# A change to a kernel

A Trainium2 kernel in Tile. Each change is traced through the code before it is run; then its result is given, and at the end why.

## The inputs

The reference program's inputs, by name, type and shape:

~~~text
L0_attn_x: float32 [8, 512, 128]
L0_attn_wavelengths: float32 [128]
L0_attn_phase_bias: float32 [128]
L0_attn_Wq: float32 [128, 128]
L0_attn_bq: float32 [128]
L0_attn_Wk: float32 [128, 128]
L0_attn_bk: float32 [128]
L0_attn_Wv: float32 [128, 128]
L0_attn_bv: float32 [128]
L0_attn_Wo: float32 [128, 128]
L0_attn_bo: float32 [128]
L0_ffn_gate_w: float32 [8, 128]
L0_ffn_expert_w: float32 [8, 128, 128]
L1_attn_W_in: float32 [128, 512]
L1_attn_K_conv: float32 [4, 1, 256]
L1_attn_b_conv: float32 [256]
L1_attn_W_x: float32 [128, 96]
L1_attn_W_dt: float32 [64, 256]
L1_attn_b_dt: float32 [256]
L1_attn_A_log: float32 [256, 16]
L1_attn_D: float32 [256]
L1_attn_W_out: float32 [256, 128]
L1_attn_b_out: float32 [128]
L1_ffn_sim_matrix: float32 [128, 16]
L1_ffn_gates: float32 [16]
L1_ffn_q_proj: float32 [16, 128, 64]
L1_ffn_k_proj: float32 [16, 128, 64]
L1_ffn_v_proj: float32 [16, 128, 64]
L1_ffn_o_proj: float32 [16, 64, 128]
~~~

## The kernel

This version passes the check below. Parts that the changes do not touch are left out, as marked.

~~~python
import math
from contextlib import ExitStack
import concourse.bass as bass
import concourse.tile as tile
from concourse import mybir
from concourse._compat import with_exitstack
from concourse.masks import make_identity
F32 = mybir.dt.float32
FR = mybir.dt.float32r
BF = mybir.dt.bfloat16
I32 = mybir.dt.int32
AF = mybir.ActivationFunctionType
ALU = mybir.AluOpType
AX = mybir.AxisListType
P = 128
EPS = 1e-5
EXP_LN = "natural_log_exp_and_others"
ROUND = 12582912.0
TWO_PI = 2.0 * math.pi
HALF_DOWN = 0.49999997
MOE_ACT = (1, 3, 5, 7)
QKV_ACT = (1, 3, 5, 7)
PART_BUFS, HS_BUFS, DA_BUFS = 3, 3, 3
LN_BUFS = dict(xn=1, xnT=1, xp=2)
GROUPS = ((0, 1, 2, 3), (4, 5, 6, 7))
WAVE, PHASE, BQ, BK, BV, BCONV, DSKIP, ALOG, NCOLS = 0, 1, 2, 3, 4, 5, 7, 9, 41
BO, BOUT, GATES, WAVER, BDT, KCONV, NROWS = 0, 128, 256, 272, 400, 656, 1680
# ... lines 28 to 45 left out
):
    nc = tc.nc
    B, S, C = x_in.shape
    J = S // P
    NE0 = gate_w.shape[1]
    NE1 = sim_w.shape[1]
    HD1 = 64
    W3 = 3 * HD1
    NH = 2
    NS = 16
    DTR = 64
    const = ctx.enter_context(tc.tile_pool(name="const", bufs=1))
    small = ctx.enter_context(tc.tile_pool(name="small", bufs=2))
    dram = ctx.enter_context(tc.tile_pool(name="dram", bufs=2, space=bass.MemoryType.DRAM))
    f32 = lambda ap: ap.bitcast(F32)
    since, fence = [], [None]
    def behind(i, name):
        tc.add_manual_dep(
            i.ins,
            name,
            mybir.DependencyInfo(mybir.DependencyClass.NoSync, mybir.DependencyReason.DATA),
            reason="table order",
        )
    def act(*args, **kwargs):
        i = nc.scalar.activation(*args, **kwargs)
        if fence[0] is not None:
            behind(i, fence[0])
        since.append(i.ins.name)
    def other_table(calls):
        for args, kwargs in calls:
            i = nc.scalar.activation(*args, **kwargs)
            for name in since:
                behind(i, name)
            since[:] = [i.ins.name]
        keep_exp_ln()
    def keep_exp_ln():
        i = nc.scalar.preload_act_table_set(EXP_LN)
        for name in since:
            behind(i, name)
        since[:] = []
        fence[0] = i.ins.name
    def weave(parts):
        steps = []
        for i, (start, end, n, gen) in enumerate(parts):
            steps += [(start + (end - start) * k / n, i, gen) for k in range(n)]
        for _, _, gen in sorted(steps, key=lambda v: v[:2]):
            next(gen)
        for _, _, _, gen in parts:
            for _ in gen:
                raise AssertionError("a step too many")
    xs = [const.tile([P, J, C], F32, tag=f"x{b}", name=f"x{b}") for b in range(B)]
    def load_x(b):
        nc.sync.dma_start(xs[b], x_in[b].rearrange("(j p) c -> p j c", p=P))
    def load(pool, name, src, tag=None):
        t = pool.tile(list(src.shape), F32, tag=tag or name, name=name)
        nc.sync.dma_start(t, src)
        return t
# ... lines 103 to 105 left out
    ident = const.tile([P, P], F32, tag="ident", name="ident")
    make_identity(nc, ident)
    ident_bf = const.tile([P, P], BF, tag="ident_bf", name="ident_bf")
    nc.vector.tensor_copy(ident_bf, ident)
    ones = const.tile([P, P], F32, tag="ones", name="ones")
    nc.gpsimd.memset(ones, 1.0)
    half_pi = const.tile([P, 1], F32, tag="half_pi", name="half_pi")
    nc.gpsimd.memset(half_pi, math.pi / 2)
    mask = const.tile([P, P], BF, tag="mask", name="mask")
# ... lines 115 to 118 left out
    rank_i = small.tile([P, NE1], I32, tag="rank_i", name="rank_i", bufs=1)
    nc.gpsimd.iota(rank_i, pattern=[[-1, NE1]], base=NE1, channel_multiplier=0)
    rank = const.tile([P, NE1], F32, tag="rank", name="rank")
    nc.vector.tensor_copy(rank, rank_i)
    def split_into(hi, lo, src):
        nc.scalar.copy(hi, src)
        nc.vector.tensor_sub(lo, src, f32(hi))
    def parts_of(pool, shape, name):
        return [pool.tile(shape, FR, tag=f"{name}_{i}", name=f"{name}_{i}") for i in ("hi", "lo")]
    def split(pool, src, name):
        both = parts_of(pool, list(src.shape), name)
        split_into(*both, src)
        return both
    def product3(out, lhs, rhs, first=True, final=True):
        for k, (a, b) in enumerate(((0, 0), (0, 1), (1, 0))):
            nc.tensor.matmul(out, lhsT=lhs[a], rhs=rhs[b], start=first and k == 0, stop=final and k == 2)
    def rsqrt(v, name, up=0):
        n = v.shape[1]
        y = small.tile([P, n], F32, tag=f"rs_y{n}", name=f"y_{name}")
        a = small.tile([P, n], F32, tag=f"rs_a{n}", name=f"a_{name}")
        act(a, v, AF.Ln, scale=float(2.0 ** (2 * up)))
        act(y, a, AF.Exp, scale=-0.5)
        if up:
            nc.vector.tensor_scalar_mul(y, y, float(2.0**up))
        nc.vector.tensor_mul(a, v, y)
        nc.vector.scalar_tensor_tensor(a, a, -0.5, y, ALU.mult, ALU.mult)
        nc.vector.scalar_tensor_tensor(y, a, 1.5, y, ALU.add, ALU.mult)
        return y
    def ln_scales(g, name):
        n = len(g) * J
        tile_of = lambda tag, *more: small.tile([P, n, *more], F32, tag=f"{tag}{n}", name=f"{tag}_{name}")
# ... lines 150 to 165 left out
    def normed(lnp, b, i, scales, name, pt):
        x, (rstd, off, _) = xs[b], scales
        xn = lnp.tile([P, J, C], F32, tag="xn", name=f"xn_{name}", bufs=LN_BUFS["xn"])
# ... lines 169 to 179 left out
    def normed_whole(lnp, psum, b, i, scales, name, kind=""):
        pt = psum("tr", [P, S], f"ptx_{name}")
        normed(lnp, b, i, scales, name, pt)
        xnT = lnp.tile([P, S], F32, tag=f"xnT{kind}", name=f"xnT_{name}", bufs=LN_BUFS[f"xnT{kind}"])
        nc.scalar.copy(xnT, pt)
        return xnT
    def halves_of(lnp, xnT, name, kind=""):
        xp = [lnp.tile([P, S], FR, tag=f"x{i}{kind}", name=f"x{i}_{name}", bufs=LN_BUFS[f"xp{kind}"]) for i in "hl"]
        nc.scalar.copy(xp[0], xnT)
        nc.gpsimd.tensor_sub(xp[1], xnT, f32(xp[0]))
        return xp
    def tok(parts, j):
        return [t[:, j * P : (j + 1) * P] for t in parts]
    def bc(v, n):
        return v.unsqueeze(2).to_broadcast([P, v.shape[1], n])
    def gate_tile(tag, r, n, name):
        return small.tile([P, r, NE1], F32, tag=f"{tag}_{r}", name=f"{tag}_{name}", bufs=1)[:, :, :n]
    def first_max(lg, name):
        _, r, n = lg.shape
        m = small.tile([P, r], F32, tag=f"{name[:2]}m{r}", name=f"m_{name}", bufs=2)
        nc.vector.tensor_reduce(m, lg, AX.X, ALU.max)
        oh = gate_tile(f"{name[:2]}oh", r, n, name)
        nc.vector.tensor_tensor(oh, lg, bc(m, n), ALU.is_equal)
        rk = rank[:, NE1 - n :].unsqueeze(1).to_broadcast([P, r, n])
        nc.vector.tensor_mul(oh, oh, rk)
        top = small.tile([P, r], F32, tag=f"top_r{r}", name=f"r_{name}", bufs=2)
        nc.vector.tensor_reduce(top, oh, AX.X, ALU.max)
        nc.vector.tensor_tensor(oh, rk, bc(top, n), ALU.is_equal)
        return m, oh
    def top2(lg, name):
        m1, oh1 = first_max(lg, f"t1{name}")
        rest = gate_tile("rest", lg.shape[1], lg.shape[2], name)
        nc.vector.scalar_tensor_tensor(rest, oh1, -1e30, lg, ALU.mult, ALU.add)
        m2, oh2 = first_max(rest, f"t2{name}")
        return m1, oh1, m2, oh2
    MOE_STEPS = 1 + 2 * J + 1
    def moe_gates(pool, psum, g, name, held):
        scales = ln_scales(g, name)
        yield
        r = len(g) * J
        lg = gate_tile("lg", r, NE0, name)
        xnTs = []
        for i, b in enumerate(g):
            xnT = normed_whole(pool, psum, b, i, scales, f"{name}{b}")
            pl = psum("tr", [P, J, NE0], f"pl_{name}{b}")
            for j in range(J):
                nc.tensor.matmul(pl[:, j, :], lhsT=xnT[:, j * P : (j + 1) * P], rhs=gw, start=True, stop=True)
            nc.scalar.copy(lg[:, i * J : (i + 1) * J, :], pl)
            xnTs.append(xnT)
            yield
        m1, oh1, m2, oh2 = top2(lg, name)
        e = small.tile([P, r], F32, tag=f"moe_e{r}", name=f"e_{name}")
        nc.vector.tensor_sub(e, m2, m1)
        act(e, e, AF.Exp)
        s = small.tile([P, r], F32, tag=f"moe_r{r}", name=f"s_{name}")
        nc.vector.tensor_scalar(s, e, 1.0, 2.0, ALU.add, ALU.mult)
        nc.vector.reciprocal(s, s)
        nc.vector.tensor_mul(e, e, s)
        nc.vector.tensor_mul(oh1, oh1, bc(s, NE0))
        nc.vector.tensor_mul(oh2, oh2, bc(e, NE0))
        w = small.tile([P, r, NE0], F32, tag=f"moe_w{r}", name=f"w_{name}", bufs=2)
        nc.vector.tensor_add(w, oh1, oh2)
        for i, b in enumerate(g):
            held[name[:2], b] = xnTs[i], w[:, i * J : (i + 1) * J, :]
        yield
    def moe(pool, psum, b, name, held):
        x = xs[b]
        xnT, w = held.pop((name[:2], b))
        xp = halves_of(pool, xnT, name)
        yield
        sums = {}
        half = NE0 // 2
        for h in range(2):
            for j in range(J):
# ... lines 254 to 257 left out
                for i in range(half):
                    k = h * half + i
                    if k in MOE_ACT:
                        if k not in sums:
                            sums[k] = pool.tile(
# ... lines 263 to 275 left out
    PHASE_STEPS = 5 + 2 * J
    def scales_of(g, name, held):
        scales = ln_scales(g, name)
        for i, b in enumerate(g):
            held[name[:2], b] = i, scales
        yield
    def phase_attention(pool, psum, b, held):
        xnT = normed_whole(pool, psum, b, *held.pop(("pa", b)), f"pa{b}", "a")
        xp = halves_of(pool, xnT, f"pa{b}", "a")
        yield
        angles = []
        for i in range(2):
            pq = psum("mm", [P, S], f"pq_{b}_{i}")
            product3(pq, [t[:, i, :] for t in wqk], xp)
            turn = pool.tile([P, S], F32, tag="turn", name=f"turn_{b}_{i}")
            nc.scalar.activation(turn, pq, AF.Identity, bias=shift[:, i : i + 1])
            n = pool.tile([P, S], F32, tag="whole", name=f"n_{b}_{i}", bufs=1)
            nc.vector.tensor_scalar(n, turn, ROUND, ROUND, ALU.add, ALU.subtract)
            f = pool.tile([P, S], F32, tag="frac", name=f"f_{b}_{i}", bufs=2)
            nc.vector.tensor_sub(f, turn, n)
            nc.vector.tensor_scalar(f, f, HALF_DOWN, -HALF_DOWN, ALU.min, ALU.max)
            a = pool.tile([P, S], F32, tag="absf", name=f"a_{b}_{i}", bufs=2)
# ... lines 298 to 303 left out
        vo = pool.tile([P, J, C + 1], F32, tag="vo", name=f"vo_{b}")
# ... lines 305 to 307 left out
        hi = pool.tile([P, 4, S], FR, tag="trig_hi", name=f"trig_hi_{b}")
        lo = pool.tile([P, 4, S], FR, tag="trig_lo", name=f"trig_lo_{b}")
# ... lines 310 to 321 left out
        eT = pool.tile([P, J, S], F32, tag="eT", name=f"eT_{b}")
        for j in range(J):
            pc = psum("mm", [P, S], f"pc_{b}_{j}")
            for i in range(2):
                product3(
# ... lines 327 to 331 left out
                )
            act(eT[:, j, :], pc, AF.Exp, scale=1.0 / math.sqrt(P))
            yield
        for q in range(J):
            pz = psum("acc", [P, C + 1], f"pz_{b}_{q}")
            for j in range(J):
                nc.tensor.matmul(
                    pz, lhsT=eT[:, j, q * P : (q + 1) * P], rhs=vo[:, j, :], start=j == 0, stop=j == J - 1
                )
            r = small.tile([P, 1], F32, tag="pa_r", name=f"par_{b}_{q}")
            nc.vector.reciprocal(r, pz[:, C : C + 1])
            nc.vector.scalar_tensor_tensor(xs[b][:, q, :], pz[:, :C], r, xs[b][:, q, :], ALU.mult, ALU.add)
            yield
    QKV_STEPS = 1 + NE1 // 2 * 2 + 1
    ATT_STEPS = 1 + 2 * J + NE1 // 2 + 1
    def expert_gates(pool, psum, g, name, held):
        scales = ln_scales(g, name)
        rstd, _, cv = scales
        r = len(g) * J
        ss = small.tile([P, r], F32, tag=f"ea_ss{r}", name=f"ss_{name}")
        nc.vector.tensor_mul(ss, rstd, rstd)
        nc.vector.tensor_mul(ss, ss, cv)
        nc.vector.tensor_scalar_max(ss, ss, 1e-24)
        rn = rsqrt(ss, f"ea_{name}", up=20)
        yield
        lg = gate_tile("lg", r, NE1, name)
        xnTs = []
        for i, b in enumerate(g):
            rows = slice(i * J, (i + 1) * J)
            xnT = normed_whole(pool, psum, b, i, scales, f"{name}{b}")
            pl = psum("tr", [P, J, NE1], f"pl_{name}{b}")
            for j in range(J):
                nc.tensor.matmul(pl[:, j, :], lhsT=xnT[:, j * P : (j + 1) * P], rhs=simn, start=True, stop=True)
            nc.vector.tensor_mul(lg[:, rows, :], pl, bc(rn[:, rows], NE1))
            xnTs.append(xnT)
            yield
        nc.vector.tensor_sub(lg, lg, sg.unsqueeze(1).to_broadcast([P, r, NE1]))
        m1, oh1, _, oh2 = top2(lg, name)
        gm = small.tile([P, r], F32, tag=f"gm{r}", name=f"gm_{name}")
        nc.vector.tensor_scalar_max(gm, m1, 0.0)
        off = small.tile([P, r], F32, tag=f"off{r}", name=f"off_{name}")
        nc.vector.tensor_scalar(off, m1, 0.0, None, ALU.is_le)
        nc.vector.tensor_add(oh1, oh1, oh2)
        nc.vector.tensor_mul(oh1, oh1, bc(off, NE1))
        nc.vector.scalar_tensor_tensor(oh1, lg, 0.0, oh1, ALU.is_gt, ALU.add)
        rw = small.tile([P, r, NE1], F32, tag=f"rw{r}", name=f"rw_{name}", bufs=2)
        nc.vector.scalar_tensor_tensor(rw, lg, 0.0, bc(gm, NE1), ALU.max, ALU.subtract)
        act(rw, rw, AF.Exp)
        nc.vector.tensor_mul(rw, rw, oh1)
        rs = small.tile([P, r], F32, tag=f"rs{r}", name=f"rs_{name}")
        nc.vector.tensor_reduce(rs, rw, AX.X, ALU.add)
        nc.vector.reciprocal(rs, rs)
        nc.vector.tensor_mul(rw, rw, bc(rs, NE1))
        yield
        n = len(g)
        rw2 = pool.tile([P, J, n, 2, NE1], F32, tag="xn", name=f"rw2_{name}", bufs=LN_BUFS["xn"])
        of_batch = lambda k: rw2[:, :, :, k, :].rearrange("p j i e -> p i j e")
        rw4 = rw.rearrange("p (i j) e -> p i j e", j=J)
        nc.vector.tensor_copy(of_batch(0).bitcast(FR), rw4)
        nc.vector.tensor_sub(of_batch(1), rw4, of_batch(0))
        prw = psum("tr", [n * 2 * NE1, S], f"prw_{name}")
        for j in range(J):
            nc.tensor.transpose(
                prw[:, j * P : (j + 1) * P], rw2[:, j].rearrange("p i k e -> p (i k e)"), ident
            )
        rwT = pool.tile([n * 2 * NE1, S], FR, tag="rwT", name=f"rwT_{name}")
        nc.scalar.copy(rwT, prw)
        for i, b in enumerate(g):
            held[name[:2], b] = xnTs[i], rw[:, i * J : (i + 1) * J, :], (rwT, i * 2 * NE1)
        yield
    def expert_qkv(pool, psum, b, name, held):
        xnT, rw, rwT = held[name[:2], b]
        xp = halves_of(pool, xnT, name)
        yield
        qkv = pool.tile([P, J, W3], F32, tag="qkv", name=f"qkv_{name}")
        sums = None
        for h in range(NE1 // 2):
            parts = None
            for j in range(J):
                pp = psum("mm", [P, 2, W3], f"pp_{name}_{j}_{h}")
                product3(
                    pp.rearrange("p e w -> p (e w)"),
                    tok(xp, j),
                    [t[:, h * 2 * W3 : (h + 1) * 2 * W3] for t in pw],
                )
                if h in QKV_ACT:
                    if parts is None:
                        parts = [
                            pool.tile([P, J, W3], F32, tag="part", name=f"part_{name}_{h}_{i}", bufs=PART_BUFS)
                            for i in range(2)
                        ]
                    for i in range(2):
                        k = 2 * h + i
                        nc.scalar.activation(parts[i][:, j, :], pp[:, i, :], AF.Copy, scale=rw[:, j, k : k + 1])
                else:
                    for i in range(2):
                        k = 2 * h + i
                        if k == 0:
                            nc.vector.tensor_scalar_mul(qkv[:, j, :], pp[:, i, :], rw[:, j, k : k + 1])
                        else:
                            nc.vector.scalar_tensor_tensor(
                                qkv[:, j, :], pp[:, i, :], rw[:, j, k : k + 1], qkv[:, j, :], ALU.mult, ALU.add
                            )
                if j == 1:
                    yield
            if parts is not None:
                if sums is None:
                    sums = pool.tile([P, J, W3], F32, tag="sums", name=f"sums_{name}", bufs=1)
                    nc.gpsimd.tensor_add(sums, parts[0], parts[1])
                else:
                    nc.gpsimd.tensor_add(sums, sums, parts[0])
                    nc.gpsimd.tensor_add(sums, sums, parts[1])
            yield
        vv = pool.tile([P, J, 2, HD1], F32, tag="vv", name=f"vv_{name}", bufs=1)
        nc.gpsimd.tensor_add(
            vv,
            qkv[:, :, 2 * HD1 :].unsqueeze(2).to_broadcast([P, J, 2, HD1]),
            sums[:, :, 2 * HD1 :].unsqueeze(2).to_broadcast([P, J, 2, HD1]),
        )
        nc.gpsimd.tensor_add(qkv[:, :, : 2 * HD1], qkv[:, :, : 2 * HD1], sums[:, :, : 2 * HD1])
        held[name[:2], b] = qkv, vv, rwT
        yield
    def expert_attend(pool, psum, b, name, held, store):
        x = xs[b]
        qkv, vv, (rwT, r0) = held.pop((name[:2], b))
        own = slice(r0, r0 + 2 * NE1)
        qkT = pool.tile([HD1, 2, S], F32, tag="qkT", name=f"qkT_{name}", bufs=1)
        for i in range(2):
            pt = psum("tr", [HD1, S], f"pqk_{name}_{i}")
            for j in range(J):
                nc.tensor.transpose(pt[:, j * P : (j + 1) * P], qkv[:, j, i * HD1 : (i + 1) * HD1], ident)
            nc.scalar.activation(qkT[:, i, :], pt, AF.Copy, scale=1.0 if i else 1.0 / math.sqrt(HD1))
        yield
        den = small.tile([P, J], F32, tag="den", name=f"den_{name}")
        pat = psum("acc", [P, S], f"pat_{name}")
        for q in range(J):
            n = (q + 1) * P
            psc = psum("mm", [P, S], f"psc_{name}_{q}")
            nc.tensor.matmul(psc[:, :n], lhsT=qkT[:, 0, q * P : n], rhs=qkT[:, 1, :n], start=True, stop=False)
            nc.tensor.matmul(psc[:, q * P : n], lhsT=ident_bf, rhs=mask, start=False, stop=True)
            nm = small.tile([P, 1], F32, tag="nm", name=f"nm_{name}_{q}")
            nc.vector.tensor_reduce(nm, psc[:, :n], AX.X, ALU.max, negate=True)
            s = pool.tile([P, S], F32, tag="s", name=f"s_{name}_{q}")
# ... lines 475 to 479 left out
            sT = pool.tile([P, S], F32, tag="sT", name=f"sT_{name}_{q}")
# ... lines 481 to 490 left out
        atT = pool.tile([P, S], F32, tag="atT", name=f"atT_{name}", bufs=1)
        nc.scalar.copy(atT, pat)
        nc.vector.tensor_scalar_mul(den, den, 2.0)
        nc.vector.reciprocal(den, den)
        po = psum("acc", [P, J, C], f"po_{name}")
        for m in range(NE1 // 2):
            pm = psum("mm", [P, S], f"pm_{name}_{m}")
            nc.tensor.matmul(pm, lhsT=sel[own, m, :], rhs=rwT[own], start=True, stop=True)
            mixed = pool.tile([P, S], F32, tag="mixed", name=f"mixed_{name}_{m}", bufs=3)
            nc.vector.tensor_mul(mixed, pm, atT)
            for j in range(J):
                nc.tensor.matmul(
                    po[:, j, :],
                    lhsT=mixed[:, j * P : (j + 1) * P],
                    rhs=ow[:, m, :],
                    start=(m, j) == (0, 0),
                    stop=(m, j) == (NE1 // 2 - 1, J - 1),
                    skip_group_check=True,
                )
            yield
        for j in range(J):
            nc.vector.scalar_tensor_tensor(
                x[:, j, :], po[:, j, :], den[:, j : j + 1], x[:, j, :], ALU.mult, ALU.add
            )
        if store:
            nc.sync.dma_start(out[b].rearrange("(j p) c -> p j c", p=P), x)
        yield
    PRE_STEPS = 1 + 8 + 4 + 2 + 1 + 2
    SCAN_STEPS = NS * NH
    POST_STEPS = 1 + NH + J + 1
    def scan_prepare(pool, psum, b, held):
        xpad = [pool.tile([P, S + 4], FR, tag=f"xpad{i}", name=f"xpad{i}_{b}", bufs=1) for i in range(2)]
        for t in xpad:
            nc.gpsimd.memset(f32(t)[:, 0:1], 0.0)
            nc.gpsimd.memset(f32(t)[:, S + 1 :], 0.0)
        pt = psum("tr", [P, S], f"ptx_ss{b}")
        normed(pool, b, *held.pop(("ss", b)), f"ss{b}", pt)
        xp = [t[:, 1 : S + 1] for t in xpad]
        nc.scalar.copy(xp[0], pt)
        nc.vector.tensor_sub(xp[1], pt, f32(xp[0]))
        yield
        u = pool.tile([P, NH, S], F32, tag="u", name=f"u_{b}", bufs=1)
        for h in range(NH):
            px = psum("mm", [P, S], f"px_{b}_{h}")
            for k in range(4):
                product3(
# ... lines 537 to 544 left out
        z = pool.tile([P, J, NH * P], F32, tag="z", name=f"z_{b}")
# ... lines 546 to 553 left out
        br = pool.tile([P, S], FR, tag="br", name=f"br_{b}")
        nc.scalar.copy(br, pbc)
        nc.vector.tensor_sub(br[32 : 32 + NS], pbc[32 : 32 + NS], f32(br[32 : 32 + NS]))
        cr = pool.tile([P, S], F32, tag="cr", name=f"cr_{b}", bufs=1)
        nc.scalar.copy(cr[64 : 64 + NS], pbc[64 : 64 + NS])
        cd = dram.tile([NS, S], F32, tag="cd", name=f"cd_{b}")
# ... lines 560 to 563 left out
        dr = pool.tile([P, S], FR, tag="cr", name=f"dr_{b}", bufs=1)
# ... lines 565 to 569 left out
        dl = pool.tile([P, NH, S], F32, tag="dl", name=f"dl_{b}")
        du = pool.tile([P, NH, S], F32, tag="du", name=f"du_{b}")
        held[b] = u, z, dl, du, br, cd
        for h in range(NH):
# ... lines 574 to 578 left out
            e = pool.tile([P, S], F32, tag="sp_e", name=f"spe_{b}_{h}", bufs=1)
            w = pool.tile([P, S], F32, tag="sp_w", name=f"spw_{b}_{h}", bufs=1)
            nc.scalar.activation(e, pz, AF.Abs)
            act(e, e, AF.Exp, scale=-1.0)
            nc.scalar.activation(w, e, AF.Identity, bias=ones[:, 0:1])
            nc.vector.scalar_tensor_tensor(e, w, -1.0, e, ALU.add, ALU.subtract)
            l = w
            act(l, w, AF.Ln)
            nc.vector.scalar_tensor_tensor(l, pz, 0.0, l, ALU.max, ALU.add)
            nc.gpsimd.tensor_sub(dl[:, h, :], l, e)
            nc.gpsimd.tensor_mul(du[:, h, :], dl[:, h, :], u[:, h, :])
            yield
    def scan_states(pool, psum, b, held):
        u, z, dl, du, br, cd = held[b]
        ys = [psum("acc", [P, 2, NH * P], f"ys_{b}_{i}") for i in range(2)]
        held[b] = z, ys
        for j in range(J):
            for h in range(NH):
                nc.tensor.matmul(
                    ys[j // 2][:, j % 2, h * P : (h + 1) * P],
                    lhsT=u[:, h, j * P : (j + 1) * P],
                    rhs=dskip[:, h, :],
                    start=(j % 2, h) == (0, 0),
                    stop=False,
                    skip_group_check=True,
                )
        for n in range(NS):
            cn = pool.tile([P, S], F32, tag="cn", name=f"cn_{b}_{n}", bufs=3)
            nc.sync.dma_start(cn, cd[n : n + 1, :].to_broadcast([P, S]))
            hs = pool.tile([P, NH, S], F32, tag="hs", name=f"hs_{b}_{n}", bufs=HS_BUFS)
            for h in range(NH):
                db = psum("mm", [P, S], f"db_{b}_{n}_{h}")
                nc.tensor.matmul(
                    db, lhsT=eyeb[:, n : n + 1].to_broadcast([P, P]), rhs=br, start=True, stop=True
                )
                da = pool.tile([P, S], F32, tag="da", name=f"da_{b}_{n}_{h}", bufs=DA_BUFS)
                act(da, dl[:, h, :], AF.Exp, scale=a_neg[:, h * NS + n : h * NS + n + 1])
                nc.vector.tensor_mul(db, db, du[:, h, :])
                nc.vector.tensor_tensor_scan(hs[:, h, :], da, db, 0.0, ALU.mult, ALU.add)
                if h == 0:
                    yield
            nc.gpsimd.tensor_mul(hs, hs, cn.unsqueeze(1).to_broadcast([P, NH, S]))
            for j in range(J):
                for h in range(NH):
                    nc.tensor.matmul(
                        ys[j // 2][:, j % 2, h * P : (h + 1) * P],
                        lhsT=hs[:, h, j * P : (j + 1) * P],
                        rhs=ident,
                        is_transpose=True,
                        start=False,
                        stop=(n, j % 2, h) == (NS - 1, 1, 1),
                        skip_group_check=True,
                    )
            yield
    def scan_finish(pool, psum, b, held):
        z, ys = held.pop(b)
        for i in range(2):
            nc.vector.tensor_mul(z[:, 2 * i : 2 * i + 2, :], ys[i], z[:, 2 * i : 2 * i + 2, :])
        yield
        yzT = []
        for h in range(NH):
            pt = psum("tr", [P, S], f"pyz_{b}_{h}")
            for j in range(J):
                nc.tensor.transpose(pt[:, j * P : (j + 1) * P], z[:, j, h * P : (h + 1) * P], ident)
            yzT.append(pool.tile([P, S], F32, tag=("sp_e", "sp_w")[h], name=f"yzT_{b}_{h}", bufs=1))
            nc.scalar.copy(yzT[h], pt)
            yield
        po = psum("tr", [P, J, C], f"pso_{b}")
        nc.tensor.matmul(
            po, lhsT=ones2, rhs=bout.unsqueeze(1).to_broadcast([2, J, C]), start=True, stop=False, skip_group_check=True
        )
        for j in range(J):
            for h in range(NH):
                nc.tensor.matmul(
                    po[:, j, :],
                    lhsT=yzT[h][:, j * P : (j + 1) * P],
                    rhs=wout[:, h, :],
                    start=False,
                    stop=(j, h) == (J - 1, NH - 1),
                    skip_group_check=True,
                )
            yield
        nc.vector.tensor_add(xs[b], po, xs[b])
        yield
    MOE_T, PHASE_T, EXPERT_T, SCAN_T = 8.0, 12.0, 32.0, 44.0
    def moe_parts(pool, psum, t, g, name, held):
        parts = [(t - 2.5 * MOE_T, t - 0.2 * MOE_T, len(g) + 2, moe_gates(pool, psum, g, name, held))]
        for i, b in enumerate(g):
            parts.append((t + (i - 0.5) * MOE_T, t + (i + 1) * MOE_T, MOE_STEPS, moe(pool, psum, b, f"{name}{b}", held)))
        return parts
    def phase_parts(pool, psum, t, b, held):
        gen = phase_attention(pool, psum, b, held)
        return [(t - 1.7 * PHASE_T, t - 0.4 * PHASE_T, 5, gen), (t, t + PHASE_T, PHASE_STEPS - 5, gen)]
    def expert_parts(pool, psum, t, g, name, held, store):
        parts = [(t - 1.5 * EXPERT_T, t - 0.2 * EXPERT_T, len(g) + 3, expert_gates(pool, psum, g, name, held))]
        for i, b in enumerate(g):
            tb, nb = t + i * EXPERT_T, f"{name}{b}"
            parts.append((tb - 0.1 * EXPERT_T, tb + EXPERT_T, QKV_STEPS, expert_qkv(pool, psum, b, nb, held)))
            parts.append(
                (tb + 1.2 * EXPERT_T, tb + 2.2 * EXPERT_T, ATT_STEPS, expert_attend(pool, psum, b, nb, held, store))
            )
        return parts
    def scan_parts(pool, psum, t, b, held):
        return [
            (t - 0.98 * SCAN_T, t - 0.2 * SCAN_T, PRE_STEPS, scan_prepare(pool, psum, b, held)),
            (t, t + SCAN_T, SCAN_STEPS, scan_states(pool, psum, b, held)),
            (t + SCAN_T, t + 1.4 * SCAN_T, POST_STEPS, scan_finish(pool, psum, b, held)),
        ]
    cols = load(const, "cols", cols_in)
    const2 = ctx.enter_context(tc.tile_pool(name="const2", bufs=1))
    first = ExitStack()
    const1 = first.enter_context(tc.tile_pool(name="const1", bufs=1))
    ROWS1 = WAVER + P
    ps0 = tc.tile_pool(name="ps0", bufs=1, space=bass.MemoryType.PSUM)
    with tc.tile_pool(name="stage1", bufs=1) as stage, ps0 as pool0:
        ew = split(const1, load(stage, "ew", expert_w), "ew")
        for b in range(1, B):
            load_x(b)
        rows = stage.tile([P, ROWS1], F32, tag="rows", name="rows")
# ... lines 698 to 700 left out
        inv_row = stage.tile([P, P], F32, tag="inv_row", name="inv_row")
# ... lines 702 to 704 left out
        wqk_raw = stage.tile([P, 2, P], F32, tag="wqk_raw", name="wqk_raw")
        nc.vector.tensor_mul(wqk_raw, wa[:, 0:2, :], inv_row.unsqueeze(1).to_broadcast([P, 2, P]))
        wqk = split(const1, wqk_raw, "wqk")
        inv_w = const.tile([P, 1], F32, tag="inv_w", name="inv_w")
        nc.vector.tensor_scalar_add(inv_w, cols[:, WAVE : WAVE + 1], 1e-8)
        nc.vector.reciprocal(inv_w, inv_w)
        shift = const.tile([P, 2], F32, tag="shift", name="shift")
# ... lines 712 to 716 left out
        pvo = pool0.tile([P, 2, P], F32, tag="pvo", name="pvo")
# ... lines 718 to 721 left out
        wvo = const1.tile([P, P], F32, tag="wvo", name="wvo")
        nc.vector.tensor_copy(wvo, pvo[:, 0, :])
        bvo = const1.tile([P, P], F32, tag="bvo", name="bvo")
        nc.vector.tensor_add(bvo, pvo[:, 1, :], rows[:, BO : BO + P])
        simn = const.tile([P, NE1], F32, tag="simn", name="simn")
        sq = small.tile([P, NE1], F32, tag="sq", name="sq")
        nc.vector.tensor_mul(sq, simw, simw)
        pn = pool0.tile([P, NE1], F32, tag="pn", name="pn")
        nc.tensor.matmul(pn, lhsT=ones, rhs=sq, start=True, stop=True)
        nrm = small.tile([P, NE1], F32, tag="nrm", name="nrm")
# ... lines 732 to 735 left out
        sg = const.tile([P, NE1], F32, tag="sg", name="sg")
        act(sg, rows[:, GATES : GATES + NE1], AF.Exp, scale=-1.0)
        nc.vector.tensor_scalar_add(sg, sg, 1.0)
        nc.vector.reciprocal(sg, sg)
        a_neg = const.tile([P, NH * NS], F32, tag="a_neg", name="a_neg")
        act(a_neg, cols[:, ALOG : ALOG + NH * NS], AF.Exp)
        nc.vector.tensor_scalar_mul(a_neg, a_neg, -1.0)
        sel = const.tile([P, NE1 // 2, P], FR, tag="sel", name="sel")
        eye2 = stage.tile([P, NE1], F32, tag="eye2", name="eye2")
        nc.vector.tensor_reduce(eye2, ident.rearrange("r (a e) -> r e a", e=NE1), AX.X, ALU.add)
        nc.vector.tensor_copy(
            sel.rearrange("e m (i d) -> e (m i) d", i=2), eye2.unsqueeze(2).to_broadcast([P, NE1, HD1])
        )
        eyeb = const.tile([P, NS], FR, tag="eyeb", name="eyeb")
        nc.vector.tensor_add(eyeb, ident[:, :NS], ident[:, 32 : 32 + NS])
        dskip = const.tile([P, NH, P], F32, tag="dskip", name="dskip")
        for h in range(NH):
            nc.vector.tensor_scalar_mul(dskip[:, h, :], ident, cols[:, DSKIP + h : DSKIP + h + 1])
        ones2 = const.tile([2, P], FR, tag="ones2", name="ones2")
        nc.vector.tensor_copy(ones2, ones[:2])
# ... lines 756 to 760 left out
    bdt = const2.tile([2, NH * P], FR, tag="bdt", name="bdt")
    bout = const2.tile([2, C], FR, tag="bout", name="bout")
    ow = const2.tile([P, NE1 // 2, C], F32, tag="ow", name="ow")
    wout = const2.tile([P, NH, C], F32, tag="wout", name="wout")
    WEIGHT_STEPS = 6 + 1 + 4 + 1
    def weights(stage):
# ... lines 767 to 776 left out
        for k in range(4):
            tap = stage.tile([P, NH * P], F32, tag="tap", name=f"tap{k}")
# ... lines 779 to 784 left out
        wx2 = stage.tile([P, 2 * P], F32, tag="wx2", name="wx2")
# ... lines 786 to 789 left out
        wdt_raw = stage.tile([P, NH * P], F32, tag="wdt", name="wdt")
# ... lines 791 to 793 left out
        row = stage.tile([1, NH * P + C], F32, tag="row", name="row")
        nc.sync.dma_start(row[:, : NH * P], rows_in[:, BDT : BDT + NH * P])
        nc.sync.dma_start(row[:, NH * P :], rows_in[:, BOUT : BOUT + C])
        hi = stage.tile([1, NH * P + C], F32, tag="row_hi", name="row_hi")
        nc.scalar.copy(hi.bitcast(FR), row)
        nc.vector.tensor_sub(row.bitcast(FR), row, hi)
        for dst, cs in ((bdt, slice(0, NH * P)), (bout, slice(NH * P, NH * P + C))):
            nc.sync.dma_start(f32(dst[0:1, :]), hi[:, cs])
            nc.sync.dma_start(f32(dst[1:2, :]), row[:, cs])
        yield
    psp = ctx.enter_context(tc.tile_pool(name="ps", bufs=1, space=bass.MemoryType.PSUM))
    PSUM_BUFS = dict(mm=4, tr=2, acc=2)
    def psum(tag, shape, name):
        return psp.tile(shape, F32, tag=tag, name=name, bufs=PSUM_BUFS[tag])
    with tc.tile_pool(name="one", bufs=2) as pool, tc.tile_pool(name="stage2", bufs=1) as stage:
        LN_BUFS.update(xn=2, xnT=4, xp=2, xnTa=2, xpa=1)
        parts, held, t = [], {}, 0.0
        for g in GROUPS:
            parts += moe_parts(pool, psum, t + g[0] * MOE_T, g, "ma", held)
        t += B * MOE_T
        parts.append((t, t + 4 * PHASE_T, WEIGHT_STEPS, weights(stage)))
        for g in GROUPS:
            tg = t + g[0] * PHASE_T
            parts.append((tg - 1.8 * PHASE_T, tg, 1, scales_of(g, "pa", held)))
            for b in g:
                parts += phase_parts(pool, psum, t + b * PHASE_T, b, held)
        t += B * PHASE_T
        for g in GROUPS:
            parts += moe_parts(pool, psum, t + g[0] * MOE_T, g, "mb", held)
        weave(parts)
    first.close()
    with tc.tile_pool(name="two", bufs=2) as pool:
        LN_BUFS.update(xn=1, xnT=4, xp=2)
        parts, held, t = [], {}, 0.0
        for g in GROUPS:
            parts += expert_parts(pool, psum, t + g[0] * EXPERT_T, g, "ea", held, False)
        t += (B + 1.2) * EXPERT_T
        for g in GROUPS:
            tg = t + g[0] * SCAN_T
            parts.append((tg - 1.1 * SCAN_T, tg, 1, scales_of(g, "ss", held)))
            for b in g:
                parts += scan_parts(pool, psum, t + b * SCAN_T, b, held)
        t += (B + 0.5) * SCAN_T
        for g in GROUPS:
            parts += expert_parts(pool, psum, t + g[0] * EXPERT_T, g, "eb", held, True)
        weave(parts)
def _layouts(i):
    import numpy as np
    a = {k: np.asarray(v) for k, v in i.items()}
    halves = lambda v: v.reshape(2, 128, -1).transpose(1, 0, 2).reshape(128, -1)
    p = "L1_attn_"
    w = {c: a[f"L0_attn_W{c}"] for c in "qkvo"}
    return {
        "x_in": a["L0_attn_x"],
        "gate_w": a["L0_ffn_gate_w"].T,
        "expert_w": a["L0_ffn_expert_w"].transpose(2, 0, 1).reshape(128, -1),
        "wqkvo": np.stack([w["q"].T, w["k"].T, w["v"], w["o"].T], axis=1),
        "proj_w": np.concatenate([a[f"L1_ffn_{c}_proj"] for c in "qkv"], axis=2).transpose(1, 0, 2).reshape(128, -1),
        "o_w": a["L1_ffn_o_proj"].reshape(8, 128, 128).transpose(1, 0, 2),
        "sim_w": a["L1_ffn_sim_matrix"],
        "in_w": a[p + "W_in"],
        "x_w": a[p + "W_x"],
        "dt_w": a[p + "W_dt"],
        "out_w": a[p + "W_out"].reshape(2, 128, 128).transpose(1, 0, 2),
        "cols_in": np.concatenate(
            [a[f"L0_attn_{c}"].reshape(128, 1) for c in ("wavelengths", "phase_bias", "bq", "bk", "bv")]
            + [halves(a[p + c]) for c in ("b_conv", "D", "A_log")],
            axis=1,
        ),
        "rows_in": np.concatenate(
            [a["L0_attn_bo"], a[p + "b_out"], a["L1_ffn_gates"], a["L0_attn_wavelengths"], a[p + "b_dt"]]
            + [a[p + "K_conv"].reshape(-1)]
        ).reshape(1, -1),
    }
def kernel(**inputs):
# ... lines 869 to 873 left out
    for name, v in _layouts(inputs).items():
        v = np.ascontiguousarray(v)
        arrays[f"{name}_dram"] = v
        args.append(
            nc.dram_tensor(f"{name}_dram", v.shape, mybir.dt.from_np(v.dtype), kind="ExternalInput").ap()
        )
    shape = inputs["L0_attn_x"].shape
    args.append(nc.dram_tensor("out_dram", shape, F32, kind="ExternalOutput").ap())
# ... lines 882 to 885 left out
~~~

## The check

Each version is built for the chip and then run in the instruction-level simulator with its race detector on. The run must end, and the outputs must be finite and agree with the reference within bounds. A version can fail by a data race, a semaphore race, a deadlock, NaN or inf, wrong values, a read of memory that it has not written, or a refusal by the build. The simulator fills memory that was never written with NaN and refuses most reads of bytes that still belong to an earlier tile. Tile gives a tile its slot at its first write; tiles of one tag take their slots in the order in which the code first writes them, while other ready work may be reordered; a deadlock over slots is found when the kernel is built.

## Change 1, to the kernel above

~~~diff
--- before.py
+++ after.py
@@ -23,6 +23,8 @@
 PART_BUFS, HS_BUFS, DA_BUFS = 3, 3, 3
 LN_BUFS = dict(xn=1, xnT=1, xp=2)
 GROUPS = ((0, 1, 2, 3), (4, 5, 6, 7))
+BEFORE = (((0, 1), (-1.5, -0.98)), ((2, 3), (0.02, 1.02)), ((4, 5), (2.02, 3.02)), ((6, 7), (4.02, 5.02)))
+BEHIND = (((0, 1), (2.4, 3.2)), ((2, 3), (4.4, 5.2)), ((4, 5), (6.4, 6.95)), ((6,), (7.5,)), ((7,), (8.34,)))
 WAVE, PHASE, BQ, BK, BV, BCONV, DSKIP, ALOG, NCOLS = 0, 1, 2, 3, 4, 5, 7, 9, 41
 BO, BOUT, GATES, WAVER, BDT, KCONV, NROWS = 0, 128, 256, 272, 400, 656, 1680
 @with_exitstack
@@ -193,7 +195,7 @@
     def bc(v, n):
         return v.unsqueeze(2).to_broadcast([P, v.shape[1], n])
     def gate_tile(tag, r, n, name):
-        return small.tile([P, r, NE1], F32, tag=f"{tag}_{r}", name=f"{tag}_{name}", bufs=1)[:, :, :n]
+        return small.tile([P, r, n], F32, tag=tag, name=f"{tag}_{name}", bufs=1)
     def first_max(lg, name):
         _, r, n = lg.shape
         m = small.tile([P, r], F32, tag=f"{name[:2]}m{r}", name=f"m_{name}", bufs=2)
@@ -333,7 +335,7 @@
             act(eT[:, j, :], pc, AF.Exp, scale=1.0 / math.sqrt(P))
             yield
         for q in range(J):
-            pz = psum("acc", [P, C + 1], f"pz_{b}_{q}")
+            pz = psum(("acc", "ys")[q % 2], [P, C + 1], f"pz_{b}_{q}")
             for j in range(J):
                 nc.tensor.matmul(
                     pz, lhsT=eT[:, j, q * P : (q + 1) * P], rhs=vo[:, j, :], start=j == 0, stop=j == J - 1
@@ -358,7 +360,7 @@
         xnTs = []
         for i, b in enumerate(g):
             rows = slice(i * J, (i + 1) * J)
-            xnT = normed_whole(pool, psum, b, i, scales, f"{name}{b}")
+            xnT = normed_whole(pool, psum, b, i, scales, f"{name}{b}", name[1])
             pl = psum("tr", [P, J, NE1], f"pl_{name}{b}")
             for j in range(J):
                 nc.tensor.matmul(pl[:, j, :], lhsT=xnT[:, j * P : (j + 1) * P], rhs=simn, start=True, stop=True)
@@ -394,7 +396,7 @@
             nc.tensor.transpose(
                 prw[:, j * P : (j + 1) * P], rw2[:, j].rearrange("p i k e -> p (i k e)"), ident
             )
-        rwT = pool.tile([n * 2 * NE1, S], FR, tag="rwT", name=f"rwT_{name}")
+        rwT = pool.tile([n * 2 * NE1, S], FR, tag=f"rwT{name[1]}", name=f"rwT_{name}", bufs=1)
         nc.scalar.copy(rwT, prw)
         for i, b in enumerate(g):
             held[name[:2], b] = xnTs[i], rw[:, i * J : (i + 1) * J, :], (rwT, i * 2 * NE1)
@@ -517,7 +519,7 @@
         yield
     PRE_STEPS = 1 + 8 + 4 + 2 + 1 + 2
     SCAN_STEPS = NS * NH
-    POST_STEPS = 1 + NH + J + 1
+    POST_STEPS = NH + J + 1
     def scan_prepare(pool, psum, b, held):
         xpad = [pool.tile([P, S + 4], FR, tag=f"xpad{i}", name=f"xpad{i}_{b}", bufs=1) for i in range(2)]
         for t in xpad:
@@ -590,51 +592,54 @@
             yield
     def scan_states(pool, psum, b, held):
         u, z, dl, du, br, cd = held[b]
-        ys = [psum("acc", [P, 2, NH * P], f"ys_{b}_{i}") for i in range(2)]
-        held[b] = z, ys
-        for j in range(J):
-            for h in range(NH):
+        held[b] = z
+        for h in range(NH):
+            ys = psum("ys", [P, J, P], f"ys_{b}_{h}")
+            for j in range(J):
                 nc.tensor.matmul(
-                    ys[j // 2][:, j % 2, h * P : (h + 1) * P],
+                    ys[:, j, :],
                     lhsT=u[:, h, j * P : (j + 1) * P],
                     rhs=dskip[:, h, :],
-                    start=(j % 2, h) == (0, 0),
+                    start=j == 0,
                     stop=False,
                     skip_group_check=True,
                 )
-        for n in range(NS):
-            cn = pool.tile([P, S], F32, tag="cn", name=f"cn_{b}_{n}", bufs=3)
-            nc.sync.dma_start(cn, cd[n : n + 1, :].to_broadcast([P, S]))
-            hs = pool.tile([P, NH, S], F32, tag="hs", name=f"hs_{b}_{n}", bufs=HS_BUFS)
-            for h in range(NH):
-                db = psum("mm", [P, S], f"db_{b}_{n}_{h}")
-                nc.tensor.matmul(
-                    db, lhsT=eyeb[:, n : n + 1].to_broadcast([P, P]), rhs=br, start=True, stop=True
-                )
-                da = pool.tile([P, S], F32, tag="da", name=f"da_{b}_{n}_{h}", bufs=DA_BUFS)
-                act(da, dl[:, h, :], AF.Exp, scale=a_neg[:, h * NS + n : h * NS + n + 1])
-                nc.vector.tensor_mul(db, db, du[:, h, :])
-                nc.vector.tensor_tensor_scan(hs[:, h, :], da, db, 0.0, ALU.mult, ALU.add)
-                if h == 0:
-                    yield
-            nc.gpsimd.tensor_mul(hs, hs, cn.unsqueeze(1).to_broadcast([P, NH, S]))
-            for j in range(J):
-                for h in range(NH):
+            for m in range(NS // 2):
+                cn = pool.tile([P, 2, S], F32, tag="cn", name=f"cn_{b}_{h}_{m}", bufs=2)
+                nc.sync.dma_start(
+                    cn, cd[2 * m : 2 * m + 2, :].rearrange("n s -> (n s)").unsqueeze(0).to_broadcast([P, 2 * S])
+                )
+                hs = pool.tile([P, 2, S], F32, tag="hs", name=f"hs_{b}_{h}_{m}", bufs=HS_BUFS)
+                for i in range(2):
+                    n = 2 * m + i
+                    db = psum("mm", [P, S], f"db_{b}_{n}_{h}")
                     nc.tensor.matmul(
-                        ys[j // 2][:, j % 2, h * P : (h + 1) * P],
-                        lhsT=hs[:, h, j * P : (j + 1) * P],
-                        rhs=ident,
-                        is_transpose=True,
-                        start=False,
-                        stop=(n, j % 2, h) == (NS - 1, 1, 1),
-                        skip_group_check=True,
+                        db, lhsT=eyeb[:, n : n + 1].to_broadcast([P, P]), rhs=br, start=True, stop=True
                     )
-            yield
+                    da = pool.tile([P, S], F32, tag="da", name=f"da_{b}_{n}_{h}", bufs=DA_BUFS)
+                    act(da, dl[:, h, :], AF.Exp, scale=a_neg[:, h * NS + n : h * NS + n + 1])
+                    nc.vector.tensor_mul(db, db, du[:, h, :])
+                    nc.vector.tensor_tensor_scan(hs[:, i, :], da, db, 0.0, ALU.mult, ALU.add)
+                    if i == 0:
+                        yield
+                nc.gpsimd.tensor_mul(hs, hs, cn)
+                for i in range(2):
+                    for j in range(J):
+                        nc.tensor.matmul(
+                            ys[:, j, :],
+                            lhsT=hs[:, i, j * P : (j + 1) * P],
+                            rhs=ident,
+                            is_transpose=True,
+                            start=False,
+                            stop=(m, i, j) == (NS // 2 - 1, 1, J - 1),
+                            skip_group_check=True,
+                        )
+                if m == NS // 2 - 1:
+                    zh = z[:, :, h * P : (h + 1) * P]
+                    nc.vector.tensor_mul(zh, ys, zh)
+                yield
     def scan_finish(pool, psum, b, held):
-        z, ys = held.pop(b)
-        for i in range(2):
-            nc.vector.tensor_mul(z[:, 2 * i : 2 * i + 2, :], ys[i], z[:, 2 * i : 2 * i + 2, :])
-        yield
+        z = held.pop(b)
         yzT = []
         for h in range(NH):
             pt = psum("tr", [P, S], f"pyz_{b}_{h}")
@@ -660,7 +665,8 @@
             yield
         nc.vector.tensor_add(xs[b], po, xs[b])
         yield
-    MOE_T, PHASE_T, EXPERT_T, SCAN_T = 8.0, 12.0, 32.0, 44.0
+    MOE_T, PHASE_T = 8.0, 12.0
+    SLOT_T = 115.0
     def moe_parts(pool, psum, t, g, name, held):
         parts = [(t - 2.5 * MOE_T, t - 0.2 * MOE_T, len(g) + 2, moe_gates(pool, psum, g, name, held))]
         for i, b in enumerate(g):
@@ -670,19 +676,20 @@
         gen = phase_attention(pool, psum, b, held)
         return [(t - 1.7 * PHASE_T, t - 0.4 * PHASE_T, 5, gen), (t, t + PHASE_T, PHASE_STEPS - 5, gen)]
     def expert_parts(pool, psum, t, g, name, held, store):
-        parts = [(t - 1.5 * EXPERT_T, t - 0.2 * EXPERT_T, len(g) + 3, expert_gates(pool, psum, g, name, held))]
-        for i, b in enumerate(g):
-            tb, nb = t + i * EXPERT_T, f"{name}{b}"
-            parts.append((tb - 0.1 * EXPERT_T, tb + EXPERT_T, QKV_STEPS, expert_qkv(pool, psum, b, nb, held)))
+        parts = [(t[0] - 0.2 * SLOT_T, t[0] - 0.04 * SLOT_T, len(g) + 3, expert_gates(pool, psum, g, name, held))]
+        for tb, b in zip(t, g):
+            nb = f"{name}{b}"
+            parts.append((tb - 0.03 * SLOT_T, tb + 0.36 * SLOT_T, QKV_STEPS, expert_qkv(pool, psum, b, nb, held)))
             parts.append(
-                (tb + 1.2 * EXPERT_T, tb + 2.2 * EXPERT_T, ATT_STEPS, expert_attend(pool, psum, b, nb, held, store))
+                (tb + 0.4 * SLOT_T, tb + 0.72 * SLOT_T, ATT_STEPS, expert_attend(pool, psum, b, nb, held, store))
             )
         return parts
     def scan_parts(pool, psum, t, b, held):
         return [
-            (t - 0.98 * SCAN_T, t - 0.2 * SCAN_T, PRE_STEPS, scan_prepare(pool, psum, b, held)),
-            (t, t + SCAN_T, SCAN_STEPS, scan_states(pool, psum, b, held)),
-            (t + SCAN_T, t + 1.4 * SCAN_T, POST_STEPS, scan_finish(pool, psum, b, held)),
+            (t - 0.24 * SLOT_T, t - 0.23 * SLOT_T, 1, scales_of((b,), "ss", held)),
+            (t - 0.22 * SLOT_T, t, PRE_STEPS, scan_prepare(pool, psum, b, held)),
+            (t, t + SLOT_T, SCAN_STEPS, scan_states(pool, psum, b, held)),
+            (t + SLOT_T, t + 1.12 * SLOT_T, POST_STEPS, scan_finish(pool, psum, b, held)),
         ]
     cols = load(const, "cols", cols_in)
     const2 = ctx.enter_context(tc.tile_pool(name="const2", bufs=1))
@@ -802,7 +809,7 @@
             nc.sync.dma_start(f32(dst[1:2, :]), row[:, cs])
         yield
     psp = ctx.enter_context(tc.tile_pool(name="ps", bufs=1, space=bass.MemoryType.PSUM))
-    PSUM_BUFS = dict(mm=4, tr=2, acc=2)
+    PSUM_BUFS = dict(mm=4, tr=2, acc=1, ys=1)
     def psum(tag, shape, name):
         return psp.tile(shape, F32, tag=tag, name=name, bufs=PSUM_BUFS[tag])
     with tc.tile_pool(name="one", bufs=2) as pool, tc.tile_pool(name="stage2", bufs=1) as stage:
@@ -823,19 +830,14 @@
         weave(parts)
     first.close()
     with tc.tile_pool(name="two", bufs=2) as pool:
-        LN_BUFS.update(xn=1, xnT=4, xp=2)
-        parts, held, t = [], {}, 0.0
-        for g in GROUPS:
-            parts += expert_parts(pool, psum, t + g[0] * EXPERT_T, g, "ea", held, False)
-        t += (B + 1.2) * EXPERT_T
-        for g in GROUPS:
-            tg = t + g[0] * SCAN_T
-            parts.append((tg - 1.1 * SCAN_T, tg, 1, scales_of(g, "ss", held)))
-            for b in g:
-                parts += scan_parts(pool, psum, t + b * SCAN_T, b, held)
-        t += (B + 0.5) * SCAN_T
-        for g in GROUPS:
-            parts += expert_parts(pool, psum, t + g[0] * EXPERT_T, g, "eb", held, True)
+        LN_BUFS.update(xn=1, xnTa=2, xnTb=2, xp=2)
+        parts, held = [], {}
+        for g, at in BEFORE:
+            parts += expert_parts(pool, psum, [v * SLOT_T for v in at], g, "ea", held, False)
+        for b in range(B):
+            parts += scan_parts(pool, psum, b * SLOT_T, b, held)
+        for g, at in BEHIND:
+            parts += expert_parts(pool, psum, [v * SLOT_T for v in at], g, "eb", held, True)
         weave(parts)
 def _layouts(i):
     import numpy as np
~~~

### Trace

**Step 1. The diff, in order.**
- `BEFORE`/`BEHIND`: start times for pairs of batches, then singles.
- `gate_tile`: the tag loses its `_{r}`, the shape becomes `[P, r, n]`, and `bufs=1` stays.
- `pz`: alternates between PSUM tags `acc` and `ys`.
- `normed_whole` in `expert_gates`: tag `xnTa` or `xnTb`.
- `rwT`: tag `rwTa` or `rwTb`, one slot each.
- `POST_STEPS` loses 1. `scan_states` goes half by half with one `ys` bank, `cn`/`hs` as `[P, 2, S]`, and z multiplied inside.
- `scan_finish`: takes only z.
- `SLOT_T`, `expert_parts`, `scan_parts`: new times, and scales per batch.
- `PSUM_BUFS`: `acc=1, ys=1`.
- Final weave: `ea`, scan and `eb` parts now run among each other.

**Step 2. Sizes.** `GATES, WAVER` = 256, 272 gives NE1 = 16. `GROUPS` gives B = 8. A `[P, S]` F32 tile filling one 2 KiB bank gives S = 512 and J = 4, which agrees with the `ys` shape `[P, J, P]`. PSUM is 4+2+1+1 = 8 banks, all that exist.

**Step 3. Do the step counts agree with the yields?** Scan: 2 halves × 8 m × 2 yields = 32 = `NS * NH`. Finish: 2 + 4 + 1 = 7 = `NH + J + 1`. Gates: 1 + n + 1 + 1 = `len(g) + 3`. QKV: 1 + 16 + 1 = 18. All agree.

**Step 4. Is the new `ys` accumulation sound?** `start=j == 0` clears the bank's bits once. Columns for j = 1..3 then overwrite, and the fp32 transposes add. The Trainium skill's PSUM page says that a first_mm matmul clears bits over the whole 2 KiB bank, and that later matmuls overwrite where the bit is clear; this order fits that. `nc.vector.tensor_mul(zh, ys, zh)` has one PSUM input, which is legal. It ends each half before the next `ys` is first written, so one slot suffices. Sound.

**Step 5. `gate_tile`, `xnTa`/`xnTb`.** Gate intervals in slots begin at -1.7, -0.18, 1.82, 2.2, 3.82, 4.2, 6.2, 7.3 and 8.14, each at most 0.16 long, so no two overlap. Each shared tag is finished with before its next user. For `xnTb`, batch 5's last read comes at 6.92, before the gates at 7.3. These close on the times.

**Step 6. Does `rwTb` with one slot block?** The gates of `(6,)` write it at 7.42. Batch 5's attend runs 7.35 to 7.67 and reads the old one from 7.51 on. So the write must wait for work later in the code. It holds one of two `tr` banks meanwhile. Other ready work may move ahead, and the reads use `mm` and `acc`; this alone makes no cycle in the printed lines. Lines 481 to 490 are left out and could use `tr`, but a second bank remains.

**Step 7. Which QKV generators overlap now?** Batch 5 of `ea` (call it A) runs from 3.02 - 0.03 = 2.99 to 3.38. Batch 1 of `eb` (call it B) runs from 3.17 to 3.56. Each step is 0.39/18 = 0.02167, so B's step k falls at A's step 8.31 + k. Both use `sums` (`bufs=1`), `part` (`PART_BUFS` = 3) and `mm` (4). In the old times the next generator began only at A's step 16.4, so `sums` tiles did not cross.

**Step 8. The order by hand.** Step 1+2h writes j = 0, 1; step 2+2h writes j = 2, 3 and the adds.
- A11 (3.228), h = 5, j = 0, 1: parts A5p0 and A5p1 take two slots.
- B3 (3.235), h = 1: B1p0 takes the third; B1p1 waits.
- A12 (3.250): A's adds free A5p0 and A5p1; B1p1 gets a slot.
- B4 (3.257): B's parts fill, then `nc.gpsimd.tensor_add(sums, parts[0], parts[1])` is the first write of B's `sums`.
- A15 (3.315), h = 7, j = 0, 1.
- B7 (3.322), h = 3, j = 0, 1.
- A16 (3.337), h = 7, j = 2, 3 and the adds into A's `sums`.
- A17 (3.358): `vv` and `qkv` read A's `sums` for the last time.

**Step 9. Can B4's add run before A17?** No. The single `sums` slot belongs to A's tile until the reads in A17. Hence B1p0 and B1p1 keep two of three `part` slots until A17. Does A reach A17 without them?
- At A15 A7p0 takes the third slot and A7p1 finds none. The activations of `pp[:, 1, :]` for j = 0, 1 cannot run, so these two `pp` tiles stay in two `mm` banks.
- At B7 the next two `pp` tiles of `mm` in code order are B's j = 0, 1. Their activations write B3p0 and B3p1, which come behind A7p1 in the order of `part`. They stay too.
- That makes four `mm` banks held. A16's `pp` for j = 2 comes next on the tag and has no bank.

**Step 10. Could A7p0 be added and freed early?** That would give A7p1 its slot. But the add reads all of `parts[0]`, including j = 2 and 3, whose matmuls are the ones without a bank. Scan `db` tiles in between only use the same banks and give them back after their own scan; they cannot free the four. Reordering other ready work does not help either, since the order within `mm`, `part` and `sums` follows the code.

**Step 11. The cycle.** A's `sums` release needs A16's adds. Those need A's `pp` j = 2, which needs an `mm` bank. A's held banks need A7p1, which needs a `part` slot from B1p0 or B1p1. Those need B's `sums`, which needs A's `sums` released. The pair batch 7 of `ea` (5.02) and batch 3 of `eb` (5.2) repeats the same 0.18 offset.

**Step 12. Remaining places.** `vv` (`bufs=1`) is also first written by B at 3.538, before A's attend has finished its q loop at about 3.56, another wait on later code. `acc` goes pat, po, then the next pat, in code order. The `cn` load gives a `[P, 2 * S]` source to a `[P, 2, S]` tile of equal element count; whether the builder takes the differing shapes cannot be seen, and the Trainium skill does not say. The SBUF total cannot be formed, as pool lines are left out.

**Step 13. Forecast.** The arithmetic of the scan holds. The ring over `sums`, `part` and `mm` follows from tag order alone, so it is expected on every schedule, and the build should report the deadlock. A refusal over the `cn` shapes or over space ranks below as merely possible.

Verdict before the run: it deadlocks (chance of passing: 6 in 100).

### Result

The version deadlocked.

~~~text
DeadlockException: Deadlock detected!
Tile xpad1_5_10064 (needed by I-10067, InstMemset from kernel.py::526) is waiting for a slot of tag 'xpad1' of pool 'two' (bufs=1); all of that tag's slots are held by xpad1_4_8635.
Tile xpad0_5_10063 (needed by I-10065, InstMemset from kernel.py::526) is waiting for a slot of tag 'xpad0' of pool 'two' (bufs=1); all of that tag's slots are held by xpad0_4_8634.
Tile xn_ea6_8782 (needed by I-8783, InstTensorScalarPtr from kernel.py::178) is waiting for a slot of tag 'xn' of pool 'two' (bufs=1); all of that tag's slots are held by xn_ss4_8641.
Tile ys_3_1_8282 (needed by I-8283, InstMatmult from kernel.py::599) is waiting for a slot of tag 'ys' of pool 'ps' (bufs=1); all of that tag's slots are held by ys_3_0_7569.
Tile sums_eb1_7954 (needed by I-7955, InstTensorTensor from kernel.py::442) is waiting for a slot of tag 'sums' of pool 'two' (bufs=1); all of that tag's slots are held by sums_ea5_7705.
Tile part_ea5_7_1_8033 (needed by I-8035, InstActivation from kernel.py::427) is waiting for a slot of tag 'part' of pool 'two' (bufs=3); all of that tag's slots are held by part_ea5_7_0_8032, part_eb1_1_0_7909, part_eb1_1_1_7910.
Tile cn_3_0_7_8191 (needed by I-8192, InstDMACopy from kernel.py::609) is waiting for a slot of tag 'cn' of pool 'two' (bufs=2); all of that tag's slots are held by cn_3_0_5_8019, cn_3_0_6_8114.
Tile pp_ea5_2_7_8056 (needed by I-8057, InstMatmult from kernel.py::136) is waiting for a slot of tag 'mm' of pool 'ps' (bufs=4); all of that tag's slots are held by pp_ea5_0_7_8028, pp_ea5_1_7_8036, pp_eb1_0_3_8042, pp_eb1_1_3_8050.
Tile da_3_14_0_8196 (needed by I-8197, InstActivation from kernel.py::72) is waiting for a slot of tag 'da' of pool 'two' (bufs=3); all of that tag's slots are held by da_3_11_0_8086, da_3_12_0_8119, da_3_13_0_8137.
If the tiles on a line above must be live at the same time, raise bufs= for their tag or give some of them another tag.
[cut]
~~~

## Trying a fix

Steps 7 to 11 found this: `sums_eb1` waits for `sums_ea5`, `part_ea5_7_1` for `part_eb1_1_0` and `part_eb1_1_1`, `pp_ea5_2_7` for four `mm` banks. `BEHIND` starts 3.2 and 5.2 cause it. A repair must part both QKV pairs; retiming also parts `vv` and `acc` and needs no bytes.

~~~diff
--- before.py
+++ after.py
@@ -25,5 +25,5 @@
 GROUPS = ((0, 1, 2, 3), (4, 5, 6, 7))
 BEFORE = (((0, 1), (-1.5, -0.98)), ((2, 3), (0.02, 1.02)), ((4, 5), (2.02, 3.02)), ((6, 7), (4.02, 5.02)))
-BEHIND = (((0, 1), (2.4, 3.2)), ((2, 3), (4.4, 5.2)), ((4, 5), (6.4, 6.95)), ((6,), (7.5,)), ((7,), (8.34,)))
+BEHIND = (((0, 1), (2.4, 3.4)), ((2, 3), (4.4, 5.4)), ((4, 5), (6.4, 6.95)), ((6,), (7.5,)), ((7,), (8.34,)))
 WAVE, PHASE, BQ, BK, BV, BCONV, DSKIP, ALOG, NCOLS = 0, 1, 2, 3, 4, 5, 7, 9, 41
 BO, BOUT, GATES, WAVER, BDT, KCONV, NROWS = 0, 128, 256, 272, 400, 656, 1680
~~~

The last QKV steps of batches 5 and 7 of `ea` fall at 3.358 and 5.358; `eb` now starts at 3.37 and 5.37. Its attends end by 4.12 and 6.12, before `rwTb` is rewritten at 4.328 and 6.328. No tile grows. The later wait on `rwTb` at 7.42 stays, with one `tr` bank free. That wait, left-out lines and checks the deadlock hid are the risk; passing is likely. Chance of passing: 83 in 100.

The patched version passed the check.

The run confirms that the deadlock is gone; the patched version was not run on a chip. The patch cures the fault and gives up the QKV overlaps of ea5 with eb1 and ea7 with eb3. "A repair must part both QKV pairs" is too strong: by the same trace, `sums` tags split by kind would also break the ring; that was not run, and it needs more bytes, whose total cannot be formed here. The move to 5.4 was not tested alone.

## Why change 1 failed

Rule: the tiles of one tag are first written in code order, as the check's text says, and a slot returns only after the last use of its tile. So two interleaved generators can each hold what the other's next tile needs.

In the passing kernel the next QKV began at step 16.4 of the last. Only its `halves_of` step came before the old `sums` was read out.

The times 3.4 and 5.4 restore that separation, now by 0.012 slots.

On a chip. The build stops while the instructions are being ordered, so no program exists and nothing reaches a chip.

The trace in hindsight. Steps 7 to 11 decided it, and they hold. Step 2's S = 512 rests on a tile filling a bank; the input list gives it too, with `L0_attn_x` as [8, 512, 128]. The patched version's pass settles step 12's `cn` doubt, since it has the same load; the message alone lists the load of `cn_3_0_7` as an InstDMACopy from kernel.py::609, so the instruction was made with the differing shapes. The second pair of step 11, ea7 with eb3, is not named in the part of the message that is shown; the patched version moves it too. The `vv` crossing of step 12 is gone there: eb1's last QKV step comes at 3.738, after the last step of ea5's q loop at 3.562. Step 6's `rwTb` wait remains, with the write at 7.42 and reads of the old tile from 7.51 on, and the run passed with it. Whether lines 481 to 490 use `tr` stays unseen.

To carry over. When start times of woven generators change, list the slots that two generators with common tags hold at each step; look for any held tile, here the `bufs=1` accumulator `sums`, whose release needs a tile queued behind tiles of the other generator that themselves wait for that release.
